# A change to a kernel

A Trainium2 kernel in raw Bass. Each change is traced through the code before it is run; then its result is given, and at the end why.

## The inputs

From the reference program:

~~~python
kernel_name = 'mk_adj_preln_d2_adj_r2_1d5219'
_drawn_inputs = setup_inputs
def setup_inputs(seed: int=0):
    np.random.seed(seed)
    _w = jnp.asarray
    def _rec_inputs():
        import jax
        import jax.numpy as jnp
        _gk = jax.random.key(seed)
        x = -0.0002928 + 1 * jax.random.normal(jax.random.fold_in(_gk, 1), (2048, 256), jnp.float32)
        _a = jax.random.bernoulli(jax.random.fold_in(_gk, 2), 0.0078125, (2048, 2048))
        _a = jnp.logical_or(_a, jnp.swapaxes(_a, -1, -2))
        _a = jnp.logical_or(_a, jnp.eye(2048, dtype=bool))
        _af = _a.astype(jnp.float32)
        _af = _af * jax.random.uniform(jax.random.fold_in(_gk, 3), (2048, 2048), jnp.float32, 0.05, 1000000000.0)
        adj = _af
        return (x, adj)
    x, adj = _rec_inputs()
    def _L0_gnn_setup():
        import jax, jax.numpy as jnp
        import numpy as np
        N_HEADS = 4
        N_HIDDEN = 256
        SLOPE = 0.01
        NEG = -1000000000.0
        key = jax.random.key(seed)
        k1, k2, k3, k4 = jax.random.split(key, 4)
        N, F_IN = (4096, 256)
        h = jax.random.normal(k1, (N, F_IN), dtype=jnp.float32)
        W = jax.random.normal(k2, (F_IN, N_HIDDEN * N_HEADS), dtype=jnp.float32) * 0.05
        a = jax.random.normal(k3, (N_HEADS, 2 * N_HIDDEN, 1), dtype=jnp.float32) * 0.05
        adj_mat = jnp.where(jax.random.uniform(k4, (N, N)) < 0.01, 0.0, NEG).astype(jnp.float32)
        return {'h': h, 'adj_mat': adj_mat, 'W': W, 'a': a}
    _L0_gnn_all = _L0_gnn_setup()
    _L0_gnn_in = {k: v for k, v in _L0_gnn_all.items() if k in ('W', 'a')}
    del _L0_gnn_all
    def _L1_gnn_setup():
        import jax, jax.numpy as jnp
        import numpy as np
        N = 4096
        F_IN = 256
        F_OUT = 256
        DENSITY = 0.01
        key = jax.random.key(seed)
        k_x, k_adj, k_w, k_b = jax.random.split(key, 4)
        input_features = jax.random.normal(k_x, (N, F_IN), dtype=jnp.float32)
        adj = (jax.random.uniform(k_adj, (N, N)) < DENSITY).astype(jnp.float32)
        idx = jnp.arange(N)
        adj = adj.at[idx, idx].set(1.0)
        W = jax.random.normal(k_w, (F_IN, F_OUT), dtype=jnp.float32) / np.sqrt(F_IN)
        b = jax.random.normal(k_b, (F_OUT,), dtype=jnp.float32) * 0.01
        return {'input_features': input_features, 'adj': adj, 'W': W, 'b': b}
    _L1_gnn_all = _L1_gnn_setup()
    _L1_gnn_in = {k: v for k, v in _L1_gnn_all.items() if k in ('W', 'b')}
    del _L1_gnn_all
    return {'x': x, 'adj': adj, 'L0_gnn_W': _L0_gnn_in['W'], 'L0_gnn_a': _L0_gnn_in['a'], 'L1_gnn_W': _L1_gnn_in['W'], 'L1_gnn_b': _L1_gnn_in['b']}
def setup_inputs(seed=0):
    import zlib
    import numpy as np
    out = dict(_drawn_inputs(seed))
    spreads = {}
    factors = {'L1_gnn_b': 6.897}
    for name, (base, spread) in spreads.items():
        noise = np.random.default_rng([zlib.crc32(name.encode()), seed]).standard_normal(out[name].shape)
        drawn = base * np.exp(spread * noise) if base else spread * noise
        out[name] = jnp.asarray(drawn.astype(out[name].dtype))
    for name, factor in factors.items():
        out[name] = (out[name] * factor).astype(out[name].dtype)
    return out
~~~

## The kernel

This version passes the check below. Parts that the changes do not touch are left out, as marked.

~~~python
from contextlib import ExitStack
import concourse.bass as bass
from concourse import mybir
P = 128
N = 2048
F = 256
HEADS = 4
NB = N // P
FK = F // P
UNITS = NB * HEADS
CH = N // 2
CB = CH // P
SLOPE = 0.01
EPS = 1e-5
# ... lines 15 to 25 stand in the diff
    with ctx:
        where = {"": (nc.sbuf_base + 63) // 64 * 64}
        def size(shape, dt):
# ... lines 29 to 35 stand in the diff
            where[""] = at + (size(shape, dt) + 31) // 32 * 32
            assert where[""] <= nc.sbuf_usable_end, name
            return nc.alloc_sbuf_tensor_at(name, shape, dt, offset=at)
        def alias(name, shape, dt, over, skip=0):
            return nc.alloc_sbuf_tensor_at(name, shape, dt, offset=where[over] + skip)
        D = place("dst_rows", [P, HEADS, N], fp32)
        AT = place("mask_t", [P, NB, N], u8)
        H = place("h_split", [P, NB, 2 * F], f32r)
        W = place("w0_split", [P, FK, HEADS, 2 * F], f32r)
# ... lines 45 to 50 stand in the diff
        UT = place("u_t", [P, 2, F], f32r)
        W1 = place("w1", [P, FK, F], fp32)
        B1 = place("b1_rows", [P, F], fp32)
        XR = place("x_res", [P, F], fp32)
        XS = place("x_sum", [P, F], fp32)
        X1 = place("x1", [P, F], fp32)
        HN1 = place("x1_norm", [P, F], fp32)
# ... lines 58 to 63 stand in the diff
        rinv = place("row_inv", [P, HEADS], fp32)
        stat = place("stat", [P, 6], fp32)
        mv = place("mean_var", [P, 2], fp32)
        veps = place("var_eps", [P, 1], fp32)
        rstd = place("rstd", [P, 1], fp32)
        power = place("power", [P, NB], fp32)
        deg = place("deg", [P, NB], fp32)
        rdeg = place("rdeg", [P, NB], fp32)
        XA = alias("x_all", [P, NB, F], fp32, "logits")
        WR = alias("w0_raw", [P, FK, HEADS, F], fp32, "adj_dst")
# ... lines 74 to 96 stand in the diff
        def sem(name):
            return ctx.enter_context(nc.semaphore(name))
        x_in = [sem(f"x_in{g}") for g in range(4)]
        w0_in, a0_in, w1_in, b1_in = sem("w0_in"), sem("a0_in"), sem("w1_in"), sem("b1_in")
# ... lines 101 to 113 stand in the diff
        probs_ready = sem("probs_ready")
        rinv_ready = sem("rinv_ready")
        chunk_transposed = sem("chunk_transposed")
        hi_ready, lo_ready = sem("hi_ready"), sem("lo_ready")
        chunk_multiplied = sem("chunk_multiplied")
# ... lines 119 to 125 stand in the diff
        norm1_ready, h1_transposed, h1_ready, hid_summed, hid_ready = (
            sem("norm1_ready"), sem("h1_transposed"), sem("h1_ready"), sem("hid_summed"),
            sem("hid_ready"))
        hid_hi_ready, hid_lo_ready = sem("hid_hi_ready"), sem("hid_lo_ready")
# ... lines 130 to 137 stand in the diff
            for ib in range(first):
# ... lines 139 to 142 left out
        def final(ib):
            return isinstance(ib, int) and ib == NB - 1
        block = ctx.enter_context(nc.Block())
        @block.sync
        def _(sp):
            for g in range(4):
                sp.dma_start(XA[:, 4 * g:4 * g + 4, :], blocks(x)[:, 4 * g:4 * g + 4, :]).then_inc(x_in[g], 16)
            sp.dma_start(AB[:, :, :].rearrange("p h d -> p (h d)"), a0.rearrange("h d o -> (h d o)").partition_broadcast(P)).then_inc(a0_in, 16)
            sp.dma_start(WR[:, :, :, :], w0.rearrange("(k p) (h d) -> p k h d", p=P, h=HEADS)).then_inc(w0_in, 16)
# ... lines 152 to 167 stand in the diff
                if not isinstance(ib, int) or ib >= 1:
# ... lines 169 to 184 stand in the diff
                    store(2 * pair + j, j)
            for j in range(2):
                sp.wait_ge(out_stored[j], 8 * NB)
        @block.gpsimd
        def _(pool):
            nc.gpsimd.memset(ident[:, :], 0.0).then_inc(zeroed, 1)
            nc.gpsimd.memset(power[:, :], -0.5).then_inc(power_ready, 1)
# ... lines 192 to 211 stand in the diff
                pool.wait_ge(veps_ready, b + 1)
# ... lines 213 to 253 stand in the diff
                                     bias=src[:, bass.ds(u, 1)]).then_inc(relu_ready, 1)
            def exp(u, h):
                act.wait_ge(logits_ready, u + 1)
                if not isinstance(u, int) or u >= HEADS:
                    act.wait_ge(rinv_ready, u - HEADS + 1)
                nc.scalar.activation(E[:, h % 2, :], E[:, h % 2, :], ACT.Exp, scale=-1.0,
                                     bias=nmax[:, h:h + 1], accum_out=rsum[:, h:h + 1]).then_inc(probs_ready, 1)
# ... lines 261 to 265 left out
            def u_half(v, h):
                act.wait_ge(rinv_ready, v + 1)
                if not isinstance(v, int) or v >= 1:
                    act.wait_ge(u_ready, v)
                act.wait_ge(chunk_multiplied, 2 * v + 2)
                nc.scalar.activation(UH[:, :], ACC[h % 2][:, F:2 * F], ACT.Copy,
                                     scale=rinv[:, h:h + 1]).then_inc(half_ready, 1)
            def ut_high(v):
                if not isinstance(v, int) or v >= 1:
                    act.wait_ge(w_multiplied, v)
                act.wait_ge(u_transposed, v + 1)
                nc.scalar.activation(UT[:, 0, :], PM[:, 0:F], ACT.Copy).then_inc(ut_hi_ready, 1)
            def h1_relu(b):
                if not isinstance(b, int) or b >= 1:
                    act.wait_ge(hid_summed, b)
                act.wait_ge(h1_transposed, b + 1)
                nc.scalar.activation(HT1[:, :, :], PM[:, 0:F].rearrange("p (k c) -> p k c", k=FK),
                                     ACT.Relu).then_inc(h1_ready, 1)
# ... lines 284 to 299 stand in the diff
                    relu_term(u + 3, (h + 3) % 4)
# ... lines 301 to 307 left out
            def body(ib):
# ... lines 309 to 332 stand in the diff
                    act.wait_ge(out_sum_ready, ib - 1)
                act.wait_ge(out_summed, ib + 1)
                if not isinstance(ib, int):
                    act.sem_inc(passed_act, 1)
                nc.scalar.activation(OH[:, j, :], ACC[j][:, F:2 * F], ACT.Copy,
                                     scale=rdeg[:, bass.ds(ib, 1)]).then_inc(out_half_ready, 1)
# ... lines 339 to 342 left out
            with act.Fori(1, NB // 2 - 1) as pair:
                for j in range(2):
                    out_half(2 * pair + j, j)
                    cast(2 * pair + j + 2, j)
            for j in range(2):
                out_half(NB - 2 + j, j)
        @block.tensor
# ... lines 350 to 356 stand in the diff
                    for k in range(FK):
                        c = (b * FK + k) * P
# ... lines 359 to 389 stand in the diff
                    last = nc.tensor.transpose(PP[m][:, j * P:(j + 1) * P], E[:, e, c:c + P], ident[:, :])
                last.then_inc(chunk_transposed, 1)
            def multiply(k, h, c):
                n = (2 * h + c) % 4
                acc = ACC[h % 2]
# ... lines 395 to 403 left out
            def transpose_u(v):
                pe.wait_ge(u_ready, v + 1)
                for k in range(FK):
                    last = nc.tensor.transpose(PM[:, k * P:(k + 1) * P], U[:, k * P:(k + 1) * P], ident[:, :])
                last.then_inc(u_transposed, 1)
            def multiply_w(v, h):
                pe.wait_ge(ut_hi_ready, v + 1)
                for k in range(FK):
                    nc.tensor.matmul(PO[:, :], UT[:, 0, k * P:(k + 1) * P], W[:, k, h, :],
                                     start=(h == 0 and k == 0), stop=False)
                pe.wait_ge(ut_lo_ready, v + 1)
                for k in range(FK):
                    last = nc.tensor.matmul(PO[:, F:2 * F], UT[:, 1, k * P:(k + 1) * P], W[:, k, h, 0:F],
                                            start=False, stop=(h == HEADS - 1 and k == FK - 1))
                last.then_inc(w_multiplied, 1)
            def transpose_h1(b):
                pe.wait_ge(norm1_ready, b + 1)
                for k in range(FK):
                    last = nc.tensor.transpose(PM[:, k * P:(k + 1) * P], HN1[:, k * P:(k + 1) * P], ident[:, :])
                last.then_inc(h1_transposed, 1)
            def hidden(b):
                pe.wait_ge(h1_ready, b + 1)
                for k in range(FK):
                    last = nc.tensor.matmul(PM[:, 0:F], HT1[:, k, :], W1[:, k, :],
                                            start=(k == 0), stop=(k == FK - 1))
                last.then_inc(hid_summed, 1)
            def slot(ib, h):
                u = 4 * ib + h
                m0, m1 = chunk_buffers(h)
                if has(u + 1):
                    pe.wait_ge(probs_ready, u + 2)
                    pe.wait_ge(lo_ready, 2 * u + 2 if h in (0, 3) else 2 * u + 1)
                    transpose_chunk((u + 1, 0), (h + 1) % 2, m0)
# ... lines 437 to 450 stand in the diff
                    elif h == 3:
                        pe.wait_ge(mask_ready, 2 * ib + 3)
                    else:
                        pe.wait_ge(lo_ready, 2 * u + 2)
                    transpose_chunk((u + 1, 1), (h + 1) % 2, m1)
# ... lines 456 to 480 stand in the diff
            def body(ib):
# ... lines 482 to 510 stand in the diff
        @block.vector
        def _(vec):
            chain = [0]
            def link(ins):
# ... lines 515 to 568 stand in the diff
                    vec.sem_inc(passed_vec, 1)
                nc.vector.tensor_tensor_reduce(out=E[:, h % 2, :], in0=E[:, h % 2, :], in1=B[:, h % 2, :],
                                               scale=-1.0, scalar=3.0e38, op0=ALU.add, op1=ALU.min,
                                               accum_out=nmax[:, h:h + 1]).then_inc(logits_ready, 1)
# ... lines 573 to 579 left out
            def u_sum(v, h):
                if not isinstance(v, int) or v >= 1:
                    vec.wait_ge(u_transposed, v)
                vec.wait_ge(half_ready, v + 1)
                nc.vector.scalar_tensor_tensor(U[:, :], ACC[h % 2][:, 0:F], rinv[:, h:h + 1], UH[:, :],
                                               ALU.mult, ALU.add).then_inc(u_ready, 1)
            def ut_low(v):
# ... lines 587 to 596 stand in the diff
                if not isinstance(b, int) or b >= 1:
                    vec.wait_ge(x1_stored, 16 * b)
                nc.vector.tensor_tensor(XS[:, :], PO[:, F:2 * F], XR[:, :], ALU.add).then_inc(x_sum_ready, 1)
                vec.wait_ge(x_sum_ready, b + 1)
                nc.vector.tensor_tensor(X1[:, :], PO[:, 0:F], XS[:, :], ALU.add).then_inc(x1_ready, 1)
# ... lines 602 to 608 left out
                nc.vector.tensor_scalar(veps[:, :], mv[:, 1:2], EPS, None, ALU.add).then_inc(veps_ready, 1)
            def norm1(b):
                vec.wait_ge(rstd_ready, b + 1)
                if not isinstance(b, int) or b >= 1:
                    vec.wait_ge(h1_transposed, b)
# ... lines 614 to 638 stand in the diff
                    low(2 * u + 3, (2 * h + 3) % 4, m1)
# ... lines 640 to 645 stand in the diff
            low(0, 0, 1)
            low(1, 1, 0)
            mask(0, 1, 1)
            def body(ib):
# ... lines 650 to 660 stand in the diff
                vec.wait_ge(deg_ready, ib + 1)
# ... lines 662 to 676 stand in the diff
                if not isinstance(ib, int) or ib >= 2:
# ... lines 678 to 715 left out
~~~

## The check

Each version is built for the chip and then run in the instruction-level simulator with its race detector on. The run must end, and the outputs must be finite and agree with the reference within bounds. A version can fail by a data race, a semaphore race, a deadlock, NaN or inf, wrong values, a read of memory that it has not written, or a refusal by the build. The simulator fills memory that was never written with NaN and refuses most reads of bytes that still belong to an earlier tile.

## Change 1, to the kernel above

~~~diff
--- before.py
+++ after.py
@@ -15,11 +15,13 @@
 def gnn_kernel(nc, x, adj, w0, a0, w1, b1, out):
     fp32 = mybir.dt.float32
     f32r = mybir.dt.float32r
+    bf16 = mybir.dt.bfloat16
     u8 = mybir.dt.uint8
     ALU = mybir.AluOpType
     ACT = mybir.ActivationFunctionType
     x1_dram = nc.dram_tensor("x1_scratch", (N, F), fp32, kind="Internal").ap()
     hid_dram = nc.dram_tensor("hidden_scratch", (N, F), fp32, kind="Internal").ap()
+    dst_dram = nc.dram_tensor("dst_scratch", (HEADS, NB, P), fp32, kind="Internal").ap()
     def blocks(t):
         return t.rearrange("(b p) f -> p b f", p=P)
     ctx = ExitStack()
@@ -29,7 +31,7 @@
             n = 1
             for s in shape[1:]:
                 n *= s
-            return n * {fp32: 4, f32r: 4, u8: 1}[dt]
+            return n * {fp32: 4, f32r: 4, bf16: 2, u8: 1}[dt]
         def place(name, shape, dt):
             at = where[""]
             where[name] = at
@@ -45,6 +47,7 @@
         E = place("logits", [P, 2, N], fp32)
         B = place("adj_dst", [P, 2, N], fp32)
         ADJ = place("adj_rows", [P, N], fp32)
+        MR = place("mask_rows", [P, N], bf16)
         PT = place("probs_t", [P, 4, 2, CH], f32r)
         U = place("u_rows", [P, F], fp32)
         UH = place("u_half", [P, F], fp32)
@@ -58,6 +61,7 @@
         HT1 = place("h1_t", [P, FK, P], fp32)
         HID = place("hidden", [P, F], fp32)
         ident = place("ident", [P, P], fp32)
+        ident_b = place("ident_b", [P, P], bf16)
         src = place("src_bias", [P, UNITS], fp32)
         nmax = place("neg_max", [P, HEADS], fp32)
         rsum = place("row_sum", [P, HEADS], fp32)
@@ -74,23 +78,32 @@
         AB = alias("a_rows", [P, HEADS, 2 * F], fp32, "adj_dst", 4 * N)
         HT = alias("h_t", [P, FK, N], fp32, "probs_t")
         o = 4 * FK * N
-        WDB = alias("wa_dst_cols", [P, FK, HEADS, P], fp32, "probs_t", o)
-        o += 4 * FK * HEADS * P
         WA = alias("wa", [P, FK, 2, HEADS], fp32, "probs_t", o)
         o += 4 * FK * 2 * HEADS
         JUNK = alias("junk", [P, F], fp32, "probs_t", o)
         o += 4 * F
         ST = alias("x_stats", [P, NB, 6], fp32, "probs_t", o)
         o += 4 * NB * 6
-        LN = alias("ln_terms", [P, 8, NB], fp32, "probs_t", o)
-        HIN = alias("hidden_in", [P, NB, F], fp32, "logits")
-        X1R = alias("x1_in", [P, NB, F], fp32, "adj_dst")
+        MV = alias("x_mean_var", [P, NB, 2], fp32, "probs_t", o)
+        o += 4 * NB * 2
+        VE = alias("x_var_eps", [P, NB], fp32, "probs_t", o)
+        o += 4 * NB
+        RS = alias("x_rstd", [P, NB], fp32, "probs_t", o)
+        o += 4 * NB
+        MB = alias("x_bias", [P, NB], fp32, "probs_t", o)
+        o += 4 * NB
+        DC = alias("dst_cols", [P, HEADS, NB], fp32, "probs_t", o)
+        o += 4 * NB * HEADS
+        DR = alias("dst_block_rows", [NB * HEADS, P], fp32, "probs_t", o)
+        HIN = alias("hidden_in", [P, NB, F], fp32, "adj_dst")
+        X1R = alias("x1_in", [P, NB, F], fp32, "logits")
         OH = alias("out_half", [P, 2, F], fp32, "adj_rows")
         OS = alias("out_sum", [P, 2, F], fp32, "adj_rows", 8 * F)
         OUT = alias("out_rows", [P, 2, F], fp32, "adj_rows", 16 * F)
         def psum(name, cols):
             return ctx.enter_context(nc.psum_tensor(name, [P, cols], fp32))
         PP = [psum(f"ps_chunk{i}", CH) for i in range(2)]
+        PB = [t[:, 0:CH // 2].bitcast(bf16) for t in PP]
         ACC = [psum(f"ps_acc{i}", 2 * F) for i in range(2)]
         PO = psum("ps_out", 2 * F)
         PM = psum("ps_misc", 2 * F)
@@ -101,13 +114,17 @@
         adj_in, xres_in = sem("adj_in"), sem("xres_in")
         x1_stored, hid_stored = sem("x1_stored"), sem("hid_stored")
         hid_in, x1_in, out_stored = sem("hid_in"), sem("x1_in"), [sem("out_stored0"), sem("out_stored1")]
+        dst_stored, dst_in = sem("dst_stored"), [sem(f"dst_in{h}") for h in range(HEADS)]
         zeroed, ident_ready, power_ready = sem("zeroed"), sem("ident_ready"), sem("power_ready")
+        ident_b_ready = sem("ident_b_ready")
         vec_step = sem("vec_step")
-        stats_ready, x_rstd_ready = sem("stats_ready"), sem("x_rstd_ready")
-        norm_ready, h_hi_ready, h_lo_ready = sem("norm_ready"), sem("h_hi_ready"), sem("h_lo_ready")
+        x_var_ready, x_rstd_ready, x_bias_ready = sem("x_var_ready"), sem("x_rstd_ready"), sem("x_bias_ready")
+        h_ready, h_hi_ready, h_lo_ready = sem("h_ready"), sem("h_hi_ready"), sem("h_lo_ready")
         h_transposed, ht_ready = sem("h_transposed"), sem("ht_ready")
-        wa_ready, wdb_ready, w_hi_ready, w_lo_ready = sem("wa_ready"), sem("wdb_ready"), sem("w_hi_ready"), sem("w_lo_ready")
-        src_summed, src_ready, d_summed, d_ready = sem("src_summed"), sem("src_ready"), sem("d_summed"), sem("d_ready")
+        wa_ready, w_hi_ready, w_lo_ready = sem("wa_ready"), sem("w_hi_ready"), sem("w_lo_ready")
+        sd_summed, src_ready, dst_cols_ready = sem("sd_summed"), sem("src_ready"), sem("dst_cols_ready")
+        dst_transposed, dst_rows_ready = sem("dst_transposed"), sem("dst_rows_ready")
+        adj_dst0_ready = sem("adj_dst0_ready")
         adj_dst_ready = sem("adj_dst_ready")
         relu_ready = sem("relu_ready")
         logits_ready = sem("logits_ready")
@@ -119,7 +136,8 @@
         half_ready, u_ready = sem("half_ready"), sem("u_ready")
         u_transposed, ut_hi_ready, ut_lo_ready = sem("u_transposed"), sem("ut_hi_ready"), sem("ut_lo_ready")
         w_multiplied = sem("w_multiplied")
-        adj_transposed, mask_ready = sem("adj_transposed"), sem("mask_ready")
+        mask_rows_ready = sem("mask_rows_ready")
+        mask_transposed, mask_ready = sem("mask_transposed"), sem("mask_ready")
         x_sum_ready, x1_ready, stat_ready, mv_ready, veps_ready, rstd_ready = (
             sem("x_sum_ready"), sem("x1_ready"), sem("stat_ready"), sem("mv_ready"),
             sem("veps_ready"), sem("rstd_ready"))
@@ -130,8 +148,11 @@
         cast_ready, out_summed, out_half_ready = sem("cast_ready"), sem("out_summed"), sem("out_half_ready")
         deg_ready, rdeg_ready, out_sum_ready, out_ready = (
             sem("deg_ready"), sem("rdeg_ready"), sem("out_sum_ready"), sem("out_ready"))
-        passed_vec, passed_act, passed_pool = sem("passed_vec"), sem("passed_act"), sem("passed_pool")
-        HSPLIT = [(0, 5), (5, 10), (10, 15)]
+        passed_vec, passed_act, passed_pool, passed_sp = (
+            sem("passed_vec"), sem("passed_act"), sem("passed_pool"), sem("passed_sp"))
+        HALF = NB // 2
+        BACK = NB - 2
+        HSPLIT = [(0, HALF), (HALF, BACK)]
         def has(u):
             return not isinstance(u, int) or 0 <= u < UNITS
         def block_loop(eng, body, first=2):
@@ -152,16 +173,30 @@
             sp.dma_start(ADJ[:, :], adj[0:P, :]).then_inc(adj_in, 16)
             sp.dma_start(W1[:, :, :], w1.rearrange("(k p) f -> p k f", p=P)).then_inc(w1_in, 16)
             sp.dma_start(B1[:, :], b1.partition_broadcast(P)).then_inc(b1_in, 16)
+            sp.wait_ge(dst_rows_ready, 1)
+            for h in range(HEADS):
+                sp.dma_start(dst_dram[h, :, :], DR[h * NB:(h + 1) * NB, :]).then_inc(dst_stored, 16)
+            sp.wait_ge(dst_stored, 16 * HEADS)
+            for h in range(HEADS):
+                sp.dma_start(D[:, h, :], dst_dram[h, :, :].rearrange("b p -> (b p)").partition_broadcast(P))\
+                    .then_inc(dst_in[h], 16)
+            def passed(b):
+                if not isinstance(b, int):
+                    sp.sem_inc(passed_sp, 1)
             def store_hidden(b):
                 sp.wait_ge(hid_ready, b + 1)
+                passed(b)
                 sp.dma_start(hid_dram[bass.ds(b * P, P), :], HID[:, :]).then_inc(hid_stored, 16)
             def store_x1(b):
                 sp.wait_ge(x1_ready, b + 1)
+                passed(b)
                 sp.dma_start(x1_dram[bass.ds(b * P, P), :], X1[:, :]).then_inc(x1_stored, 16)
             def body(ib):
                 if not final(ib):
-                    sp.wait_ge(adj_dst_ready, 4 * ib + 4)
-                    sp.wait_ge(adj_transposed, 2 * ib + 2)
+                    sp.wait_ge(adj_dst_ready, 4 * ib + 3)
+                    passed(ib)
+                    sp.wait_ge(mask_rows_ready, ib + 1)
+                    passed(ib)
                     sp.dma_start(ADJ[:, :], adj[bass.ds((ib + 1) * P, P), :]).then_inc(adj_in, 16)
                 if not isinstance(ib, int) or ib >= 2:
                     store_hidden(ib - 2)
@@ -169,16 +204,16 @@
                     store_x1(ib - 1)
                 sp.dma_start(XR[:, :], x[bass.ds(ib * P, P), :]).then_inc(xres_in, 16)
             block_loop(sp, body)
-            store_hidden(NB - 2)
+            sp.wait_ge(hid_stored, 16 * BACK)
+            sp.wait_ge(logits_ready, UNITS)
+            sp.dma_start(HIN[:, 0:BACK, :], blocks(hid_dram)[:, 0:BACK, :]).then_inc(hid_in, 16)
             store_x1(NB - 1)
-            sp.wait_ge(hid_stored, 16 * (NB - 1))
+            sp.wait_ge(x1_stored, 16 * NB)
             sp.wait_ge(chunk_transposed, 2 * UNITS)
-            sp.dma_start(HIN[:, 0:NB - 1, :], blocks(hid_dram)[:, 0:NB - 1, :]).then_inc(hid_in, 16)
-            sp.wait_ge(x1_stored, 16 * NB)
-            sp.wait_ge(logits_ready, UNITS)
             sp.dma_start(X1R[:, :, :], blocks(x1_dram)).then_inc(x1_in, 16)
             def store(ib, j):
                 sp.wait_ge(out_ready, ib + 1)
+                passed(ib)
                 sp.dma_start(out[bass.ds(ib * P, P), :], OUT[:, j, :]).then_inc(out_stored[j], 16)
             with sp.Fori(0, NB // 2) as pair:
                 for j in range(2):
@@ -192,20 +227,24 @@
             pool.wait_ge(zeroed, 1)
             nc.gpsimd.affine_select(out=ident[:, :], in_=ident[:, :], compare_op=ALU.not_equal, fill=1.0,
                                     base=0, pattern=[[-1, P]], channel_multiplier=1).then_inc(ident_ready, 1)
+            pool.wait_ge(ident_ready, 1)
+            nc.gpsimd.tensor_copy(ident_b[:, :], ident[:, :]).then_inc(ident_b_ready, 1)
             pool.wait_ge(power_ready, 1)
-            pool.wait_ge(stats_ready, 1)
-            nc.gpsimd.tensor_tensor(LN[:, 7, :], LN[:, 6, :], power[:, :], ALU.pow).then_inc(x_rstd_ready, 1)
+            for g in range(4):
+                c = slice(4 * g, 4 * g + 4)
+                pool.wait_ge(x_var_ready, g + 1)
+                nc.gpsimd.tensor_tensor(RS[:, c], VE[:, c], power[:, c], ALU.pow).then_inc(x_rstd_ready, 1)
             def adj_dst(ib, h):
                 u = 4 * ib + h
                 if h == 0:
                     pool.wait_ge(adj_in, 16 * (ib + 1))
                 if isinstance(u, int) and u < HEADS:
-                    pool.wait_ge(d_ready, 2 * h + 2)
+                    pool.wait_ge(dst_in[h], 16)
                 if not isinstance(u, int) or u >= 2:
                     pool.wait_ge(logits_ready, u - 1)
                     pool.sem_inc(passed_pool, 1)
-                elif u == 0:
-                    pool.wait_ge(w_lo_ready, 1)
+                elif u == 1:
+                    pool.wait_ge(adj_in, 16)
                     pool.wait_ge(wa_ready, 1)
                 nc.gpsimd.tensor_tensor(B[:, h % 2, :], ADJ[:, :], D[:, h, :], ALU.add).then_inc(adj_dst_ready, 1)
             def rstd_of(b):
@@ -213,41 +252,48 @@
                 pool.sem_inc(passed_pool, 1)
                 nc.gpsimd.tensor_tensor(rstd[:, :], veps[:, :], power[:, 0:1], ALU.pow).then_inc(rstd_ready, 1)
             def body(ib):
-                adj_dst(ib, 0)
-                if not isinstance(ib, int) or ib >= 2:
-                    rstd_of(ib - 2)
-                for h in range(1, HEADS):
-                    adj_dst(ib, h)
+                for h in range(HEADS):
+                    if not isinstance(ib, int) or ib + h >= 1:
+                        adj_dst(ib, h)
+                    if h == 1 and (not isinstance(ib, int) or ib >= 2):
+                        rstd_of(ib - 2)
             block_loop(pool, body)
             rstd_of(NB - 2)
             rstd_of(NB - 1)
         @block.scalar
         def _(act):
             for g in range(4):
-                act.wait_ge(norm_ready, 4 * g + 4)
-                nc.scalar.activation(H[:, 4 * g:4 * g + 4, 0:F], XA[:, 4 * g:4 * g + 4, :],
-                                     ACT.Relu).then_inc(h_hi_ready, 1)
+                act.wait_ge(x_bias_ready, g + 1)
+                for b in range(4 * g, 4 * g + 4):
+                    last = nc.scalar.activation(XA[:, b, :], XA[:, b, :], ACT.Relu, scale=RS[:, b:b + 1],
+                                                bias=MB[:, b:b + 1])
+                last.then_inc(h_ready, 1)
             for g in range(4):
                 act.wait_ge(h_transposed, g + 1)
                 nc.scalar.activation(
                     HT[:, :, 4 * g * P:(4 * g + 4) * P].rearrange("p k (b c) -> p b k c", b=4),
                     PP[g % 2][:, :].rearrange("p (b k c) -> p b k c", b=4, k=FK),
-                    ACT.Relu).then_inc(ht_ready, 1)
-            act.wait_ge(src_summed, 1)
-            nc.scalar.activation(src[:, :], PM[:, 0:UNITS], ACT.Copy, scale=-(1.0 - SLOPE)).then_inc(src_ready, 1)
-            for n in range(2 * HEADS):
-                act.wait_ge(d_summed, n + 1)
-                nc.scalar.activation(D[:, n // 2, (n % 2) * CH:(n % 2 + 1) * CH], PP[n % 2][:, :],
-                                     ACT.Copy).then_inc(d_ready, 1)
+                    ACT.Copy).then_inc(ht_ready, 1)
+            for g in range(4):
+                nc.scalar.activation(H[:, 4 * g:4 * g + 4, 0:F], XA[:, 4 * g:4 * g + 4, :],
+                                     ACT.Copy).then_inc(h_hi_ready, 1)
+            act.wait_ge(sd_summed, 1)
+            sd = PM[:, 0:NB * 2 * HEADS].rearrange("p (b s h) -> p b s h", s=2, h=HEADS)
+            nc.scalar.activation(DC[:, :, :].rearrange("p h b -> p b h"), sd[:, :, 1, :], ACT.Copy).then_inc(dst_cols_ready, 1)
+            nc.scalar.activation(src[:, :].rearrange("p (b h) -> p b h", h=HEADS), sd[:, :, 0, :], ACT.Copy,
+                                 scale=-(1.0 - SLOPE)).then_inc(src_ready, 1)
+            act.wait_ge(dst_transposed, 1)
+            nc.scalar.activation(DR[:, :], ACC[0][0:NB * HEADS, 0:P], ACT.Copy).then_inc(dst_rows_ready, 1)
             def relu_term(u, h):
                 if isinstance(u, int) and u < 2:
                     if u == 0:
                         act.wait_ge(src_ready, 1)
+                        act.wait_ge(h_hi_ready, 4)
                         act.wait_ge(h_lo_ready, 4)
                 else:
                     act.wait_ge(chunk_transposed, 2 * u - 2)
                 if isinstance(u, int) and u < HEADS:
-                    act.wait_ge(d_ready, 2 * u + 2)
+                    act.wait_ge(dst_in[u], 16)
                 if not isinstance(u, int):
                     act.sem_inc(passed_act, 1)
                 nc.scalar.activation(E[:, h % 2, :], D[:, h, :], ACT.Relu, scale=-(1.0 - SLOPE),
@@ -284,16 +330,16 @@
             def slot(ib, h):
                 u = 4 * ib + h
                 m0, m1 = chunk_buffers(h)
-                if h == 3 and (not isinstance(ib, int) or ib >= 1):
-                    h1_relu(ib - 1)
+                if has(u - 2):
+                    ut_high(u - 2)
                 if has(u + 1):
                     high(2 * u + 2, (2 * h + 2) % 4, m0)
-                if has(u - 1):
-                    u_half(u - 1, (h - 1) % 4)
                 if has(u + 2):
                     exp(u + 2, (h + 2) % 4)
                 if has(u - 1):
-                    ut_high(u - 1)
+                    u_half(u - 1, (h - 1) % 4)
+                if h == 3 and (not isinstance(ib, int) or ib >= 1):
+                    h1_relu(ib - 1)
                 if has(u + 1):
                     high(2 * u + 3, (2 * h + 3) % 4, m1)
                 if has(u + 3):
@@ -309,24 +355,32 @@
                 for h in range(HEADS):
                     slot(ib, h)
             block_loop(act, body)
-            u_half(UNITS - 1, 3)
-            ut_high(UNITS - 1)
             def cast(ib, j):
                 if not isinstance(ib, int) or ib >= 2:
                     act.wait_ge(out_summed, ib - 1)
                     act.sem_inc(passed_act, 1)
+                elif isinstance(ib, int):
+                    act.wait_ge(chunk_multiplied, 2 * UNITS - 3 + ib)
                 nc.scalar.activation(PT[:, j, :, :].rearrange("p t (b c) -> p (t b) c", c=P),
                                      AT[:, :, bass.ds(ib * P, P)], ACT.Copy).then_inc(cast_ready, 1)
+            def hidden_high(lo, hi, rows):
+                nc.scalar.activation(H[:, lo:hi, 0:F], rows, ACT.Copy).then_inc(hid_hi_ready, 1)
             act.wait_ge(mask_ready, 2 * NB)
+            cast(0, 0)
+            ut_high(UNITS - 2)
+            act.wait_ge(hid_in, 16)
+            act.wait_ge(chunk_multiplied, 2 * UNITS - 1)
+            hidden_high(*HSPLIT[0], HIN[:, 0:HALF, :])
+            u_half(UNITS - 1, 3)
             act.wait_ge(chunk_multiplied, 2 * UNITS)
-            cast(0, 0)
-            act.wait_ge(hid_in, 16)
-            for lo, hi in HSPLIT:
-                nc.scalar.activation(H[:, lo:hi, 0:F], HIN[:, lo:hi, :], ACT.Copy).then_inc(hid_hi_ready, 1)
+            hidden_high(*HSPLIT[1], HIN[:, HALF:BACK, :])
+            ut_high(UNITS - 1)
             cast(1, 1)
+            act.wait_ge(hid_ready, NB - 1)
+            hidden_high(NB - 2, NB - 1, HID[:, :])
             h1_relu(NB - 1)
             act.wait_ge(hid_ready, NB)
-            nc.scalar.activation(H[:, NB - 1, 0:F], HID[:, :], ACT.Copy).then_inc(hid_hi_ready, 1)
+            hidden_high(NB - 1, NB, HID[:, :])
             def out_half(ib, j):
                 act.wait_ge(rdeg_ready, ib + 1)
                 if not isinstance(ib, int) or ib >= 2:
@@ -350,7 +404,7 @@
         def _(pe):
             pe.wait_ge(ident_ready, 1)
             for g in range(4):
-                pe.wait_ge(norm_ready, 4 * g + 4)
+                pe.wait_ge(h_ready, g + 1)
                 if g >= 2:
                     pe.wait_ge(ht_ready, g - 1)
                 for b in range(4):
@@ -359,31 +413,25 @@
                         last = nc.tensor.transpose(PP[g % 2][:, c:c + P], XA[:, 4 * g + b, k * P:(k + 1) * P],
                                                    ident[:, :])
                 last.then_inc(h_transposed, 1)
-            pe.wait_ge(ht_ready, 4)
             pe.wait_ge(wa_ready, 1)
             for b in range(NB):
+                if b % 4 == 0:
+                    pe.wait_ge(ht_ready, b // 4 + 1)
                 for k in range(FK):
-                    last = nc.tensor.matmul(PM[:, 4 * b:4 * b + 4], HT[:, k, b * P:(b + 1) * P], WA[:, k, 0, :],
+                    c = b * 2 * HEADS
+                    last = nc.tensor.matmul(PM[:, c:c + 2 * HEADS], HT[:, k, b * P:(b + 1) * P], WA[:, k, :, :],
                                             start=(k == 0), stop=(k == FK - 1))
-            last.then_inc(src_summed, 1)
-            pe.wait_ge(wdb_ready, 1)
-            for n in range(2 * HEADS):
-                h, c = n // 2, (n % 2) * CH
-                if n >= 2:
-                    pe.wait_ge(d_ready, n - 1)
-                for q in range(2):
-                    for k in range(FK):
-                        last = nc.tensor.matmul(PP[n % 2][:, q * 512:(q + 1) * 512], WDB[:, k, h, :],
-                                                HT[:, k, c + q * 512:c + (q + 1) * 512],
-                                                start=(k == 0), stop=(k == FK - 1))
-                last.then_inc(d_summed, 1)
-            def adj_chunk(ib, a, m):
+            last.then_inc(sd_summed, 1)
+            pe.wait_ge(dst_cols_ready, 1)
+            nc.tensor.transpose(ACC[0][0:NB * HEADS, 0:P], DC[:, :, :].rearrange("p h b -> p (h b)"),
+                                ident[:, :]).then_inc(dst_transposed, 1)
+            def mask_chunk(ib, a, m):
                 if a == 0:
-                    pe.wait_ge(adj_in, 16 * (ib + 1))
+                    pe.wait_ge(mask_rows_ready, ib + 1)
                 for j in range(CB):
                     c = a * CH + j * P
-                    last = nc.tensor.transpose(PP[m][:, j * P:(j + 1) * P], ADJ[:, c:c + P], ident[:, :])
-                last.then_inc(adj_transposed, 1)
+                    last = nc.tensor.transpose(PB[m][:, j * P:(j + 1) * P], MR[:, c:c + P], ident_b[:, :])
+                last.then_inc(mask_transposed, 1)
             def transpose_chunk(k, e, m):
                 for j in range(CB):
                     c = (k[1]) * CH + j * P
@@ -437,14 +485,14 @@
                 if not isinstance(u, int) or u >= 2:
                     pe.wait_ge(u_ready, u - 1)
                 multiply(2 * u, h, 0)
-                if has(u - 1):
-                    if h == 0 and (not isinstance(ib, int) or ib >= 2):
-                        pe.wait_ge(hid_ready, ib - 1)
-                    elif h == 3 and (not isinstance(ib, int) or ib >= 1):
-                        pe.wait_ge(h1_ready, ib)
-                    elif not isinstance(u, int) or u > 1:
-                        pe.wait_ge(ut_lo_ready, u - 1)
-                    transpose_u(u - 1)
+                if has(u - 2):
+                    if h == 2 and (not isinstance(ib, int) or ib >= 1):
+                        pe.wait_ge(x1_ready, ib)
+                    multiply_w(u - 2, (h - 2) % 4)
+                if h == 3 and (not isinstance(ib, int) or ib >= 1):
+                    transpose_h1(ib - 1)
+                if h == 0 and (not isinstance(ib, int) or ib >= 2):
+                    hidden(ib - 2)
                 if has(u + 1):
                     if h == 0:
                         pe.wait_ge(mask_ready, 2 * ib + 2)
@@ -456,25 +504,21 @@
                 multiply(2 * u + 1, h, 1)
                 if h >= 2 and not final(ib):
                     pe.wait_ge(lo_ready, 2 * u + 3)
-                    adj_chunk(ib + 1, h - 2, h - 2)
+                    mask_chunk(ib + 1, h - 2, h - 2)
                 if has(u - 1):
-                    if h == 1 and (not isinstance(ib, int) or ib >= 1):
-                        pe.wait_ge(x1_ready, ib)
-                    multiply_w(u - 1, (h - 1) % 4)
-                if not isinstance(ib, int) or ib >= 1:
-                    if h == 2:
-                        transpose_h1(ib - 1)
-                    if h == 3:
-                        hidden(ib - 1)
-            pe.wait_ge(d_ready, 2 * HEADS - 1)
-            adj_chunk(0, 0, 0)
-            pe.wait_ge(d_ready, 2 * HEADS)
+                    if h == 3 and (not isinstance(ib, int) or ib >= 1):
+                        pe.wait_ge(h1_ready, ib)
+                    if h == 0 and (not isinstance(ib, int) or ib >= 2):
+                        pe.wait_ge(hid_ready, ib - 1)
+                    transpose_u(u - 1)
+            pe.wait_ge(ident_b_ready, 1)
+            mask_chunk(0, 0, 0)
             pe.wait_ge(probs_ready, 1)
             transpose_chunk((0, 0), 0, 1)
             pe.wait_ge(mask_ready, 1)
             transpose_chunk((0, 1), 0, 0)
             pe.wait_ge(lo_ready, 1)
-            adj_chunk(0, 1, 1)
+            mask_chunk(0, 1, 1)
             pe.wait_ge(w_lo_ready, 1)
             pe.wait_ge(h_lo_ready, 4)
             pe.wait_ge(w1_in, 16)
@@ -482,29 +526,33 @@
                 for h in range(HEADS):
                     slot(ib, h)
             block_loop(pe, body)
+            def aggregate(ib, j, lo=0, hi=NB):
+                if lo == 0:
+                    pe.wait_ge(cast_ready, ib + 1)
+                    if not isinstance(ib, int) or ib >= 2:
+                        pe.wait_ge(out_sum_ready, ib - 1)
+                mask_cols = PT[:, j, :, :].rearrange("p t (b c) -> p (t b) c", c=P)
+                for b in range(lo, hi):
+                    last = nc.tensor.matmul(ACC[j][:, :], mask_cols[:, b, :], H[:, b, :],
+                                            start=(b == 0), stop=(b == NB - 1))
+                if hi == NB:
+                    last.then_inc(out_summed, 1)
+            multiply_w(UNITS - 2, 2)
+            hidden(NB - 2)
             pe.wait_ge(hid_ready, NB - 1)
             transpose_u(UNITS - 1)
+            pe.wait_ge(hid_lo_ready, 1)
+            aggregate(0, 0, 0, HALF)
             multiply_w(UNITS - 1, 3)
+            pe.wait_ge(hid_lo_ready, 2)
+            aggregate(0, 0, HALF, BACK)
             transpose_h1(NB - 1)
+            aggregate(1, 1, 0, HALF)
             hidden(NB - 1)
-            def aggregate(ib, j):
-                pe.wait_ge(cast_ready, ib + 1)
-                if not isinstance(ib, int) or ib >= 2:
-                    pe.wait_ge(out_sum_ready, ib - 1)
-                stat_t = PT[:, j, :, :].rearrange("p t (b c) -> p (t b) c", c=P)
-                for b in range(NB):
-                    if isinstance(ib, int) and ib == 0:
-                        for n, (lo, _) in enumerate(HSPLIT):
-                            if b == lo:
-                                pe.wait_ge(hid_lo_ready, n + 1)
-                        if b == NB - 1:
-                            pe.wait_ge(hid_lo_ready, len(HSPLIT) + 1)
-                    last = nc.tensor.matmul(ACC[j][:, :], stat_t[:, b, :], H[:, b, :],
-                                            start=(b == 0), stop=(b == NB - 1))
-                last.then_inc(out_summed, 1)
-            pe.wait_ge(u_ready, UNITS)
-            aggregate(0, 0)
-            aggregate(1, 1)
+            aggregate(1, 1, HALF, BACK)
+            pe.wait_ge(hid_lo_ready, 4)
+            aggregate(0, 0, BACK, NB)
+            aggregate(1, 1, BACK, NB)
             with pe.Fori(1, NB // 2) as pair:
                 for j in range(2):
                     aggregate(2 * pair + j, j)
@@ -515,54 +563,55 @@
                 chain[0] += 1
                 ins.then_inc(vec_step, 1)
                 vec.wait_ge(vec_step, chain[0])
-            for b in range(NB):
-                if b % 4 == 0:
-                    vec.wait_ge(x_in[b // 4], 16)
-                last = nc.vector.bn_stats(ST[:, b, :], XA[:, b, :])
-            link(last)
-            me, qe, mo, qo = (ST[:, :, i] for i in (1, 2, 4, 5))
-            nc.vector.tensor_tensor(LN[:, 0, :], me, mo, ALU.add)
-            nc.vector.tensor_tensor(LN[:, 2, :], qe, qo, ALU.add)
-            link(nc.vector.tensor_tensor(LN[:, 1, :], me, mo, ALU.subtract))
-            nc.vector.tensor_tensor(LN[:, 3, :], LN[:, 1, :], LN[:, 1, :], ALU.mult)
-            nc.vector.tensor_scalar(LN[:, 5, :], LN[:, 0, :], 0.5, None, ALU.mult)
-            link(nc.vector.tensor_scalar(LN[:, 4, :], LN[:, 2, :], 1.0 / F, EPS, ALU.mult, ALU.add))
-            nc.vector.scalar_tensor_tensor(LN[:, 6, :], LN[:, 3, :], 0.25, LN[:, 4, :], ALU.mult,
-                                           ALU.add).then_inc(stats_ready, 1)
+            for g in range(4):
+                c = slice(4 * g, 4 * g + 4)
+                vec.wait_ge(x_in[g], 16)
+                for b in range(4 * g, 4 * g + 4):
+                    last = nc.vector.bn_stats(ST[:, b, :], XA[:, b, :])
+                link(last)
+                for b in range(4 * g, 4 * g + 4):
+                    last = nc.vector.bn_aggr(MV[:, b, :], ST[:, b, :])
+                link(last)
+                nc.vector.tensor_scalar(VE[:, c], MV[:, c, 1], EPS, None, ALU.add).then_inc(x_var_ready, 1)
+            for g in range(4):
+                c = slice(4 * g, 4 * g + 4)
+                vec.wait_ge(x_rstd_ready, g + 1)
+                nc.vector.scalar_tensor_tensor(MB[:, c], MV[:, c, 0], -1.0, RS[:, c], ALU.mult, ALU.mult)\
+                    .then_inc(x_bias_ready, 1)
             vec.wait_ge(w0_in, 16)
             vec.wait_ge(a0_in, 16)
             for k in range(FK):
                 for s in range(2):
                     for h in range(HEADS):
-                        if k or s or h:
-                            vec.wait_ge(vec_step, chain[0])
-                        ins = nc.vector.tensor_tensor_reduce(
+                        link(nc.vector.tensor_tensor_reduce(
                             out=JUNK[:, :], in0=WR[:, k, h, :], in1=AB[:, h, s * F:(s + 1) * F], scale=1.0,
-                            scalar=0.0, op0=ALU.mult, op1=ALU.add, accum_out=WA[:, k, s, h:h + 1])
-                        chain[0] += 1
-                        ins.then_inc(vec_step, 1)
-            vec.wait_ge(vec_step, chain[0])
+                            scalar=0.0, op0=ALU.mult, op1=ALU.add, accum_out=WA[:, k, s, h:h + 1]))
             vec.sem_inc(wa_ready, 1)
-            vec.wait_ge(x_rstd_ready, 1)
-            for b in range(NB):
-                nc.vector.tensor_scalar(XA[:, b, :], XA[:, b, :], LN[:, 5, b:b + 1], LN[:, 7, b:b + 1],
-                                        ALU.subtract, ALU.mult).then_inc(norm_ready, 1)
-            for k in range(FK):
-                last = nc.vector.tensor_copy(WDB[:, k, :, :], WA[:, k, 1, :].unsqueeze(2).to_broadcast([P, HEADS, P]))
-            last.then_inc(wdb_ready, 1)
             for g in range(4):
                 vec.wait_ge(h_hi_ready, g + 1)
-                nc.vector.scalar_tensor_tensor(H[:, 4 * g:4 * g + 4, F:2 * F], XA[:, 4 * g:4 * g + 4, :], 0.0,
-                                               H[:, 4 * g:4 * g + 4, 0:F], ALU.max, ALU.subtract).then_inc(h_lo_ready, 1)
+                nc.vector.tensor_tensor(H[:, 4 * g:4 * g + 4, F:2 * F], XA[:, 4 * g:4 * g + 4, :],
+                                        H[:, 4 * g:4 * g + 4, 0:F], ALU.subtract).then_inc(h_lo_ready, 1)
             for k in range(FK):
                 link(nc.vector.tensor_scalar(W[:, k, :, 0:F], WR[:, k, :, :], 1.0 / HEADS, None, ALU.mult))
                 last = nc.vector.scalar_tensor_tensor(W[:, k, :, F:2 * F], WR[:, k, :, :], 1.0 / HEADS,
                                                       W[:, k, :, 0:F], ALU.mult, ALU.subtract)
             last.then_inc(w_lo_ready, 1)
             vec.wait_ge(b1_in, 16)
+            def mask_rows(ib):
+                vec.wait_ge(adj_in, 16 * (ib + 1))
+                if not isinstance(ib, int) or ib >= 1:
+                    vec.wait_ge(mask_transposed, 2 * ib)
+                nc.vector.tensor_scalar(MR[:, :], ADJ[:, :], 0.0, None, ALU.not_equal).then_inc(mask_rows_ready, 1)
+            mask_rows(0)
+            vec.wait_ge(w_lo_ready, 1)
+            vec.wait_ge(dst_in[0], 16)
+            nc.vector.tensor_tensor(B[:, 0, :], ADJ[:, :], D[:, 0, :], ALU.add).then_inc(adj_dst0_ready, 1)
             def logits(u, h):
                 vec.wait_ge(relu_ready, u + 1)
-                vec.wait_ge(adj_dst_ready, u + 1)
+                if isinstance(u, int) and u == 0:
+                    vec.wait_ge(adj_dst0_ready, 1)
+                else:
+                    vec.wait_ge(adj_dst_ready, u)
                 if not isinstance(u, int) or u >= HEADS:
                     vec.wait_ge(probs_ready, u - HEADS + 1)
                 if not isinstance(u, int):
@@ -587,10 +636,10 @@
                 vec.wait_ge(ut_hi_ready, v + 1)
                 nc.vector.tensor_tensor(UT[:, 1, :], PM[:, 0:F], UT[:, 0, :], ALU.subtract).then_inc(ut_lo_ready, 1)
             def mask(ib, a, m):
-                vec.wait_ge(adj_transposed, 2 * ib + a + 1)
+                vec.wait_ge(mask_transposed, 2 * ib + a + 1)
                 nc.vector.tensor_scalar(AT[:, a * CB:(a + 1) * CB, bass.ds(ib * P, P)],
-                                        PP[m][:, :].rearrange("p (b c) -> p b c", c=P), 0.0, None,
-                                        ALU.not_equal).then_inc(mask_ready, 1)
+                                        PB[m].rearrange("p (b c) -> p b c", c=P), 1.0, None,
+                                        ALU.mult).then_inc(mask_ready, 1)
             def x1_block(b):
                 vec.wait_ge(xres_in, 16 * (b + 1))
                 vec.wait_ge(w_multiplied, 4 * b + 4)
@@ -614,25 +663,27 @@
                 nc.vector.tensor_scalar(HN1[:, :], X1[:, :], mv[:, 0:1], rstd[:, 0:1], ALU.subtract, ALU.mult)\
                     .then_inc(norm1_ready, 1)
             def hidden(b):
-                if not isinstance(b, int) or b >= 1:
+                if isinstance(b, int) and b == NB - 1:
+                    vec.wait_ge(hid_lo_ready, 3)
+                elif not isinstance(b, int) or b >= 1:
                     vec.wait_ge(hid_stored, 16 * b)
                 vec.wait_ge(hid_summed, b + 1)
                 nc.vector.tensor_tensor(HID[:, :], PM[:, 0:F], B1[:, :], ALU.add).then_inc(hid_ready, 1)
             def slot(ib, h):
                 u = 4 * ib + h
                 m0, m1 = chunk_buffers(h)
-                if h == 0 and (not isinstance(ib, int) or ib >= 2):
-                    hidden(ib - 2)
+                if has(u - 2):
+                    ut_low(u - 2)
                 if has(u + 2):
                     logits(u + 2, (h + 2) % 4)
                 if has(u + 1):
                     low(2 * u + 2, (2 * h + 2) % 4, m0)
+                if h == 1 and not final(ib):
+                    mask_rows(ib + 1)
                 if has(u - 1):
                     u_sum(u - 1, (h - 1) % 4)
-                if h == 1 and (not isinstance(ib, int) or ib >= 1):
-                    x1_block(ib - 1)
-                if has(u - 1):
-                    ut_low(u - 1)
+                if h == 0 and (not isinstance(ib, int) or ib >= 2):
+                    hidden(ib - 2)
                 if h == 2 and (not isinstance(ib, int) or ib >= 1):
                     norm1(ib - 1)
                 if has(u + 1):
@@ -640,6 +691,8 @@
                 row_inverse(u, h)
                 if h >= 2 and not final(ib):
                     mask(ib + 1, h - 2, h - 2)
+                if h == 1 and (not isinstance(ib, int) or ib >= 1):
+                    x1_block(ib - 1)
             logits(0, 0)
             mask(0, 0, 0)
             logits(1, 1)
@@ -650,11 +703,6 @@
                 for h in range(HEADS):
                     slot(ib, h)
             block_loop(vec, body, first=3)
-            hidden(NB - 2)
-            u_sum(UNITS - 1, 3)
-            ut_low(UNITS - 1)
-            x1_block(NB - 1)
-            norm1(NB - 1)
             def degree(ib):
                 nc.vector.tensor_reduce(deg[:, bass.ds(ib, 1)], AT[:, bass.ds(ib, 1), :], mybir.AxisListType.XY,
                                         ALU.add).then_inc(deg_ready, 1)
@@ -662,15 +710,22 @@
                 if not isinstance(ib, int):
                     vec.sem_inc(passed_vec, 1)
                 nc.vector.reciprocal(rdeg[:, bass.ds(ib, 1)], deg[:, bass.ds(ib, 1)]).then_inc(rdeg_ready, 1)
+            def hidden_low(n, lo, hi, rows):
+                vec.wait_ge(hid_hi_ready, n)
+                nc.vector.tensor_tensor(H[:, lo:hi, F:2 * F], rows, H[:, lo:hi, 0:F],
+                                        ALU.subtract).then_inc(hid_lo_ready, 1)
+            ut_low(UNITS - 2)
+            hidden(NB - 2)
             vec.wait_ge(hid_in, 16)
-            for n, (lo, hi) in enumerate(HSPLIT):
-                vec.wait_ge(hid_hi_ready, n + 1)
-                nc.vector.tensor_tensor(H[:, lo:hi, F:2 * F], HIN[:, lo:hi, :], H[:, lo:hi, 0:F],
-                                        ALU.subtract).then_inc(hid_lo_ready, 1)
+            hidden_low(1, *HSPLIT[0], HIN[:, 0:HALF, :])
+            u_sum(UNITS - 1, 3)
+            ut_low(UNITS - 1)
+            hidden_low(2, *HSPLIT[1], HIN[:, HALF:BACK, :])
+            x1_block(NB - 1)
+            norm1(NB - 1)
+            hidden_low(3, NB - 2, NB - 1, HID[:, :])
             hidden(NB - 1)
-            vec.wait_ge(hid_hi_ready, len(HSPLIT) + 1)
-            nc.vector.tensor_tensor(H[:, NB - 1, F:2 * F], HID[:, :], H[:, NB - 1, 0:F],
-                                    ALU.subtract).then_inc(hid_lo_ready, 1)
+            hidden_low(4, NB - 1, NB, HID[:, :])
             degree(0)
             vec.wait_ge(x1_in, 16)
             def finish(ib, j):
~~~

### Trace

1. Hunks in order.
- bf16, `dst_dram`, size entry; new SBUF `MR`, `ident_b`.
- Aliases in `probs_t`: WDB and LN go; MV, VE, RS, MB, DC, DR come. HIN moves to `adj_dst`, X1R to `logits`. PB views one bank of each PP.
- Semaphores: dst, mask and x ones replaced; HSPLIT becomes (0,8),(8,14).
- SP: DR goes to DRAM and back into D; ADJ reload waits change; tail loads reordered.
- Pool: `ident_b`, rstd in four groups, first `adj_dst` skipped, `rstd_of` moved.
- Act: layer norm in place, DC/DR copies, slot order, tail.
- PE: one source/destination product, bf16 mask transposes, `multiply_w` a slot later, split `aggregate`.
- Vector: group statistics, `mask_rows`, first B row, slot order, tail.

2. Space. Bytes per partition: D, AT, H, PT 131072; W, E, B 49152; ADJ 8192; MR 4096; U, UH, UT 4096; W1, B1 3072; XR, XS, X1, HN1 4096; HT1, HID 2048; both identities 768; src 256; small tiles about 416. The sum is 207264. The Trainium skill gives about 208 KiB usable, 212992. The aliases in PT end at 16384+64+1024+384+128+64·3+256+512 = 18944, under 32768. PSUM stays 4+2+1+1 = 8 banks.

3. Layer norm. Is XA normalised before its statistics exist? Vector links `bn_stats`, then `bn_aggr`, then VE raises `x_var_ready`; pool makes RS; vector waits `x_rstd_ready`, writes MB; act waits `x_bias_ready, g + 1`, so both RS and MB exist. relu(x·rstd − mean·rstd) is the old value. Act later reads XA for H after four `h_transposed` waits, each behind PE's `h_ready`, so its own writes have completed.

4. Destination terms. `PM[:, c:c + 2 * HEADS]` with c = 8b fills 128 columns as (b s h); each b is a closed start/stop pair. DC[p,h,b] takes s=1. The transpose of [128,64] gives 64 rows h·16+b, which DR stores as `dst_dram[h]` = [16,128]; the flattened row is b·128+p, D's column order. All four stores land (`16 * HEADS`) before the reads. ACC[0] and PM are next written by PE after `probs_ready, 1`, and act's exp comes behind both copies. DR is not overwritten before `dst_in`, which act awaits before any PT write.

5. B and ADJ. Does the vector write of `B[:, 0, :]` clash with WR, AB or the ADJ reload? WR lies on B row 0; `w_lo_ready` is awaited. AB lies on row 1; pool's u=1 awaits `wa_ready`. Pool's counts drop by one: `adj_dst_ready, u` for u≥1 and 4·ib+3 on SP agree. For ib=0 SP's count 3 includes u=2, which awaited `logits_ready` 1, after the vector's read of ADJ. Pool reads D[:,0] at u=4 with no direct `dst_in[0]` wait, but that same logits wait follows the vector's `dst_in[0]`. Closed.

6. Masks. MR is written after `adj_in`; `mask_transposed, 2 * ib` guards reuse. At ib=0, slot 1, `mask_rows(1)` needs adj_in 32, hence adj_dst(3), hence logits(1); logits(3) precedes it in that very slot, so no cycle. `mask_chunk(1,…)` runs in slots 2 and 3, later. The bf16 transposes write a bf16 view at 256-byte steps, which fits the Trainium skill's rule that transposes write the input dtype in aligned pairs. Vector reads bf16 from PSUM, which is allowed, and writes u8 in SBUF.

7. PM sharing. Slot (ib,0): `multiply_w(4ib-2)` waits ut_lo, freeing PM; `hidden(ib-2)` writes it; `hid_ready, ib - 1` precedes `transpose_u(4ib-1)`. Slots 1 and 2: `multiply_w` waits the previous ut_lo. Slot 3: `multiply_w(4ib+1)`, `transpose_h1(ib-1)`, then `h1_ready, ib` before `transpose_u(4ib+2)`. First trip: u=1 transposes 0 and u=2 multiplies it. PO: `multiply_w(4ib)` comes in slot 2 after `x1_ready, ib`; x1_block(ib-1) needs w_multiplied 4ib, raised in slot 1. Closed.

8. Pool's `rstd_of` moved behind `adj_dst(ib,1)`. Could norm1(ib-1) in vector slot (ib,2) starve? Its rstd comes in pool body ib+1 after u=4ib+5, which needs logits(4ib+3). Vector did that in slot (ib,1), and x1_block ends that slot. Middle trip ib=7: norm1(6) needs u=33, needs logits(31), done at slot (7,1). The last two are after the loop. No cycle.

9. Tail. SP stores hidden blocks 0..13, so `hid_stored` reaches 224 = 16·14, matching `hidden(14)` and the HIN load. HIN over B waits 64 logits; X1R over E waits 128 chunk transposes. `chunk_multiplied` 127 covers chunk 126, so H 0..7 is free if `multiply` reads half c of H; its indexing lines are left out. cast(0) waits 125 (chunk 124, slot 0) and cast(1) 126 (slot 1), the right PT slots.

10. Tail as a wait chain: hidden(14) → hid_ready 15. Vector hidden_low(1) needs hid_hi 1 (act, after hid_in and 127); u_half(63) then u_sum(63) → u_ready 64 → transpose_u(63). Act raises hid_hi 2 before ut_high(63), so hidden_low(2) is served; multiply_w(63) → x1(15) → norm1 → transpose_h1(15). cast(1,1) precedes `hid_ready` 15 on act, so `aggregate(1,1,0,8)` runs; h1_relu(15) → hidden(15) → hid_lo 4. HID is overwritten only after hid_lo 3, which follows act's hid_hi 3. ACC[1] is safe after u_ready 64. The split accumulations sit in separate banks ACC[0] and ACC[1], each with one start, so the zero-region hazard in the Trainium skill does not arise.

11. Weighing. No deadlock, unordered access or wrong index appears. The riskiest new access is the early write of H 0..7 beside the last multiply, closed by `act.wait_ge(chunk_multiplied, 2 * UNITS - 1)`. Left-out lines, such as the head of `ut_low`, remain a small residue. The forecast is a pass.

Verdict before the run: it passes the check (chance of passing: 80 in 100).

### Result

The version passed the check.

## Why change 1 passed

A near version failed with a data race:

~~~text
RaceCondition: Single-core race (core 0)
READ(ident_69) without proper synchronization with prior op WRITE(ident_69) which is Pool instruction #8, but this READ is only synchronized with Pool instructions through #5.
Prior Instruction I-236 :  PL TensorScalarAffineSelect out=[dt.float32@ident_69_set:[[128, 128], [1, 128]]] in=[R[Pool_val_1065353216_237], dt.float32@ident_69_set:[[128, 128], [1, 128]]] base=0 pattern=[[-1, 128]] channel_multiplier=1 compare_op=AluOpType.not_equal fill_value=nan  update:S[ident_ready]++1
[cut]
~~~

From that version to this one:

~~~diff
--- before.py
+++ after.py
@@ -228,4 +228,5 @@
             nc.gpsimd.affine_select(out=ident[:, :], in_=ident[:, :], compare_op=ALU.not_equal, fill=1.0,
                                     base=0, pattern=[[-1, P]], channel_multiplier=1).then_inc(ident_ready, 1)
+            pool.wait_ge(ident_ready, 1)
             nc.gpsimd.tensor_copy(ident_b[:, :], ident[:, :]).then_inc(ident_b_ready, 1)
             pool.wait_ge(power_ready, 1)
~~~

The place most easily broken is Pool's new read of `ident`. The change adds `nc.gpsimd.tensor_copy(ident_b[:, :], ident[:, :])` directly behind the `affine_select` that writes `ident`. `pool.wait_ge(ident_ready, 1)` between them holds the copy until the select has signalled completion. Further on, `pe.wait_ge(ident_b_ready, 1)` stands before the first `mask_chunk`, so PE sees a finished `ident_b`.

The near version differs by that one wait. Its message names the prior write, Pool instruction #8, the TensorScalarAffineSelect that updates `ident_ready`, and a READ of `ident` synchronised only through Pool #5. The reader's line is cut off; it is likely the `tensor_copy`, the access next to the missing wait.

The deciding rule comes from the message: Pool program order does not count as synchronisation. The Trainium skill's GPSIMD page says consecutive Pool instructions are no barrier between Q7 cores. Its stale-read case concerns partitions that a different core wrote; here both operands start at partition 0, so whether the near version would read stale bytes on a chip is not run. In the kernel before the change, the printed readers of the finished `ident` were on PE, behind `pe.wait_ge(ident_ready, 1)`; the in-place `affine_select` read it on Pool behind `pool.wait_ge(zeroed, 1)`.

The trace in hindsight. The outcome was right, but the place the near run shows as fragile was never tested: step 1 lists "Pool: `ident_b`" and no later step asks what orders the copy behind the select. Step 11 named the early write of H 0..7 instead.

One remark is false: step 11 counts the head of `ut_low` among the left-out lines, but its `def` stands in the listing and its wait on `ut_hi_ready` in the diff. Recounted: 207264 bytes in SBUF, 18944 bytes of PT aliases, 8 PSUM banks, `hid_stored` 224, `chunk_multiplied` 125, 126 and 127.

Step 9 rested partly on the left-out indexing in `multiply`; the simulator pass settles it for the check.

To carry over. When a change adds a Pool instruction that reads what the Pool instruction just before it wrote, look for a wait on the writer's semaphore between the two; program order on that queue does not satisfy the race detector.
